# A change to a kernel

A Trainium2 kernel in Tile. Each change is traced through the code before it is run; then its result is given, and at the end why.

## The reference

~~~python
import numpy as np
import jax
import jax.numpy as jnp
def _softmax(x, axis=-1):
    return jax.nn.softmax(x, axis=axis)
def _gelu(x):
    return jax.nn.gelu(x, approximate=True)
def _silu(x):
    return jax.nn.silu(x)
def _sigmoid(x):
    return jax.nn.sigmoid(x)
def _layernorm(x, axis=-1, eps=1e-05):
    m = jnp.mean(x, axis=axis, keepdims=True)
    v = jnp.var(x, axis=axis, keepdims=True)
    return (x - m) / jnp.sqrt(v + eps)
def _scatter_add(tgt, idx, src, axis=0):
    return tgt.at[idx].add(src)
def _segment_sum(src, seg, n):
    return jax.ops.segment_sum(src, seg, n)
kernel_name = 'mk_pixart_seq_d1_seqx_r4_8f379d'
def setup_inputs(seed: int=0):
    np.random.seed(seed)
    _w = jnp.asarray
    def _rec_inputs():
        import jax
        import jax.numpy as jnp
        _rk = jax.random.key(seed)
        x = -0.0003929 + 0.9999 * jax.random.normal(jax.random.fold_in(_rk, 1), (8, 512, 256), jnp.float32)
        _lenS = 512 - jax.random.randint(jax.random.fold_in(_rk, 7), (8,), 0, max(1, 512 // 4) + 1, jnp.int32)
        _lenS2 = 64 - jax.random.randint(jax.random.fold_in(_rk, 8), (8,), 0, max(1, 64 // 4) + 1, jnp.int32)
        cond_1024 = 0.00782532 + 1.00527 * jax.random.normal(jax.random.fold_in(_rk, 11), (8, 256), jnp.float32)
        _ctx_1024P = jax.random.normal(jax.random.fold_in(_rk, 12), (8, 16, 256), jnp.float32)
        _ctx_1024c = jax.random.dirichlet(jax.random.fold_in(_rk, 512), 0.3 * jnp.ones((16,), jnp.float32), (8, 64))
        _ctx_1024t = jnp.einsum('bsk,bkd->bsd', _ctx_1024c, _ctx_1024P)
        _ctx_1024t = _ctx_1024t * jax.lax.rsqrt(jnp.mean(jnp.square(_ctx_1024t)) + 1e-12) * 0.953939
        ctx_1024 = -0.000761806 + 0.999296 * (_ctx_1024t + 0.3 * jax.random.normal(jax.random.fold_in(_rk, 612), (8, 64, 256), jnp.float32))
        return (x, cond_1024, ctx_1024)
    x, cond_1024, ctx_1024 = _rec_inputs()
    def _L0_xcond_setup():
        import jax, jax.numpy as jnp
        import numpy as np
        H = 256
        RH = 2 * H
        E = 3
        B, T, P = (8, 512, 64)
        LN_EPS = 1e-05
        def _layer_norm(x, gamma, beta):
            mu = jnp.mean(x, axis=-1, keepdims=True)
            var = jnp.mean(jnp.square(x - mu), axis=-1, keepdims=True)
            return (x - mu) * jax.lax.rsqrt(var + LN_EPS) * gamma + beta
        key = jax.random.key(seed)
        ks = jax.random.split(key, 24)
        s = lambda fan_in: 1.0 / np.sqrt(fan_in)
        inp = {'mix_hidden_states': jax.random.normal(ks[0], (B, T, H), jnp.float32), 'global_anchor': jax.random.normal(ks[1], (B, H), jnp.float32), 'prototype_bank': jax.random.normal(ks[2], (B, P, H), jnp.float32), 'ln_gamma': jnp.ones((H,), jnp.float32), 'ln_beta': jnp.zeros((H,), jnp.float32), 'Wq': jax.random.normal(ks[3], (H, H), jnp.float32) * s(H), 'Wk': jax.random.normal(ks[4], (H, H), jnp.float32) * s(H), 'Wv': jax.random.normal(ks[5], (H, H), jnp.float32) * s(H), 'router_W': jax.random.normal(ks[6], (3 * H, E), jnp.float32) * s(3 * H), 'router_b': jnp.zeros((E,), jnp.float32), 'e_w1': jax.random.normal(ks[7], (E, 3 * H, RH), jnp.float32) * s(3 * H), 'e_b1': jnp.zeros((E, RH), jnp.float32), 'e_w2': jax.random.normal(ks[8], (E, RH, H), jnp.float32) * s(RH), 'e_b2': jnp.zeros((E, H), jnp.float32), 'gate_w1': jax.random.normal(ks[9], (3 * H, H), jnp.float32) * s(3 * H), 'gate_b1': jnp.zeros((H,), jnp.float32), 'gate_w2': jax.random.normal(ks[10], (H, H), jnp.float32) * s(H), 'gate_b2': jnp.zeros((H,), jnp.float32), 'out_w': jax.random.normal(ks[11], (H, H), jnp.float32) * s(H), 'out_b': jnp.zeros((H,), jnp.float32)}
        return inp
    _L0_xcond_all = _L0_xcond_setup()
    _L0_xcond_in = {k: v for k, v in _L0_xcond_all.items() if k in ('ln_gamma', 'ln_beta', 'Wq', 'Wk', 'Wv', 'router_W', 'router_b', 'e_w1', 'e_b1', 'e_w2', 'e_b2', 'gate_w1', 'gate_b1', 'gate_w2', 'gate_b2', 'out_w', 'out_b')}
    del _L0_xcond_all
    return {'x': x, 'cond_1024': cond_1024, 'ctx_1024': ctx_1024, 'L0_xcond_ln_gamma': _L0_xcond_in['ln_gamma'], 'L0_xcond_ln_beta': _L0_xcond_in['ln_beta'], 'L0_xcond_Wq': _L0_xcond_in['Wq'], 'L0_xcond_Wk': _L0_xcond_in['Wk'], 'L0_xcond_Wv': _L0_xcond_in['Wv'], 'L0_xcond_router_W': _L0_xcond_in['router_W'], 'L0_xcond_router_b': _L0_xcond_in['router_b'], 'L0_xcond_e_w1': _L0_xcond_in['e_w1'], 'L0_xcond_e_b1': _L0_xcond_in['e_b1'], 'L0_xcond_e_w2': _L0_xcond_in['e_w2'], 'L0_xcond_e_b2': _L0_xcond_in['e_b2'], 'L0_xcond_gate_w1': _L0_xcond_in['gate_w1'], 'L0_xcond_gate_b1': _L0_xcond_in['gate_b1'], 'L0_xcond_gate_w2': _L0_xcond_in['gate_w2'], 'L0_xcond_gate_b2': _L0_xcond_in['gate_b2'], 'L0_xcond_out_w': _L0_xcond_in['out_w'], 'L0_xcond_out_b': _L0_xcond_in['out_b']}
def reference(x, cond_1024, ctx_1024, L0_xcond_ln_gamma, L0_xcond_ln_beta, L0_xcond_Wq, L0_xcond_Wk, L0_xcond_Wv, L0_xcond_router_W, L0_xcond_router_b, L0_xcond_e_w1, L0_xcond_e_b1, L0_xcond_e_w2, L0_xcond_e_b2, L0_xcond_gate_w1, L0_xcond_gate_b1, L0_xcond_gate_w2, L0_xcond_gate_b2, L0_xcond_out_w, L0_xcond_out_b):
    import jax
    import jax.numpy as jnp
    def _L0_xcond_ref(mix_hidden_states, global_anchor, prototype_bank, ln_gamma, ln_beta, Wq, Wk, Wv, router_W, router_b, e_w1, e_b1, e_w2, e_b2, gate_w1, gate_b1, gate_w2, gate_b2, out_w, out_b):
        import jax, jax.numpy as jnp
        import numpy as np
        H = 256
        RH = 2 * H
        E = 3
        B, T, P = (8, 512, 64)
        LN_EPS = 1e-05
        def _layer_norm(x, gamma, beta):
            mu = jnp.mean(x, axis=-1, keepdims=True)
            var = jnp.mean(jnp.square(x - mu), axis=-1, keepdims=True)
            return (x - mu) * jax.lax.rsqrt(var + LN_EPS) * gamma + beta
        x = mix_hidden_states
        nx = _layer_norm(x, ln_gamma, ln_beta)
        q = nx @ Wq
        k = prototype_bank @ Wk
        v = prototype_bank @ Wv
        scores = jnp.einsum('bth,bph->btp', q, k) * H ** (-0.5)
        weights = jax.nn.softmax(scores, axis=-1)
        evidence = jnp.einsum('btp,bph->bth', weights, v)
        anchor = jnp.broadcast_to(global_anchor[:, None, :], nx.shape)
        combined = jnp.concatenate([nx, evidence, anchor], axis=-1)
        router_logits = combined @ router_W + router_b
        router_probs = jax.nn.softmax(router_logits, axis=-1)
        h = jax.nn.silu(jnp.einsum('btc,ecr->bter', combined, e_w1) + e_b1)
        expert_out = jnp.einsum('bter,erh->bteh', h, e_w2) + e_b2
        routed = jnp.sum(expert_out * router_probs[..., None], axis=-2)
        g = jax.nn.sigmoid(jax.nn.silu(combined @ gate_w1 + gate_b1) @ gate_w2 + gate_b2)
        refined_delta = g * (routed @ out_w + out_b)
        return x + refined_delta
    x = _L0_xcond_ref(x, cond_1024, ctx_1024, L0_xcond_ln_gamma, L0_xcond_ln_beta, L0_xcond_Wq, L0_xcond_Wk, L0_xcond_Wv, L0_xcond_router_W, L0_xcond_router_b, L0_xcond_e_w1, L0_xcond_e_b1, L0_xcond_e_w2, L0_xcond_e_b2, L0_xcond_gate_w1, L0_xcond_gate_b1, L0_xcond_gate_w2, L0_xcond_gate_b2, L0_xcond_out_w, L0_xcond_out_b)
    return x
_drawn_inputs = setup_inputs
def setup_inputs(seed=0):
    import zlib
    import numpy as np
    out = dict(_drawn_inputs(seed))
    spreads = {'L0_xcond_ln_gamma': (1.0, 0.2),
     'L0_xcond_ln_beta': (0.0, 0.622),
     'L0_xcond_router_b': (0.0, 0.8),
     'L0_xcond_e_b1': (0.0, 0.41),
     'L0_xcond_e_b2': (0.0, 0.1),
     'L0_xcond_gate_b1': (0.0, 0.8),
     'L0_xcond_gate_b2': (0.0, 0.8),
     'L0_xcond_out_b': (0.0, 0.1)}
    factors = {}
    for name, (base, spread) in spreads.items():
        noise = np.random.default_rng([zlib.crc32(name.encode()), seed]).standard_normal(out[name].shape)
        drawn = base * np.exp(spread * noise) if base else spread * noise
        out[name] = jnp.asarray(drawn.astype(out[name].dtype))
    for name, factor in factors.items():
        out[name] = (out[name] * factor).astype(out[name].dtype)
    return out
~~~

## The kernel

This version passes the check below. Parts that the changes do not touch are left out, as marked.

~~~python
from contextlib import ExitStack
import concourse.bass as bass
import concourse.tile as tile
from concourse import mybir
from concourse.masks import make_identity
from concourse._compat import with_exitstack
F32 = mybir.dt.float32
AF = mybir.ActivationFunctionType
ALU = mybir.AluOpType
AX = mybir.AxisListType
PSUM = bass.MemoryType.PSUM
@with_exitstack
# ... lines 13 to 36 left out
):
    nc = tc.nc
    P = 128
    B, T, H = x.shape
    CT = context.shape[1]
    E, C3, RH = e_w1.shape
    KH = H // P
    NT = T // P
    RC = RH // P
# ... lines 46 to 49 left out
    ED = E - 1
    NP = B // 2
    LN_EPS = 1e-5
    SCALE = float(H) ** -0.5
    const = ctx.enter_context(tc.tile_pool(name="const", bufs=1))
    dram = ctx.enter_context(tc.tile_pool(name="dram", bufs=2, space=bass.MemoryType.DRAM))
    setup = ctx.enter_context(tc.tile_pool(name="setup", bufs=2))
    xpool = ctx.enter_context(tc.tile_pool(name="xpool", bufs=2))
    npool = ctx.enter_context(tc.tile_pool(name="npool", bufs=2))
    work = ctx.enter_context(tc.tile_pool(name="work", bufs=2))
    hpool = ctx.enter_context(tc.tile_pool(name="hpool", bufs=1))
# ... lines 61 to 63 left out
    def bank(i, name):
        ps = psum.tile([P, 512], F32, tag=f"b{i}", name=name)
        bank_of[ps.name] = i
        return ps
    def spares(*banks):
        spare[:] = banks
    def misc(name):
# ... lines 71 to 78 stand in the diff
    behind_t = const.tile([P, 1], F32, tag="behind_t", name="behind_t")
    def gpsimd_behind(column):
        nc.gpsimd.tensor_copy(behind_t, column)
# ... lines 82 to 84 left out
    TB = 32
    NH = T // 2
    NJ = NH // TB
    SIDES = [(i, h) for i in range(2) for h in range(2)]
# ... lines 89 to 92 left out
        lo = h * NH + a * P
# ... lines 94 to 102 left out
    def load_x_blocks(b):
        S["xb", b] = xpool.tile([P, KH, T], F32, tag="xb", name=f"xb_{b}")
        load_blocks([S["xb", b][:, k, :] for k in range(KH)], x[b], 5 if b == B - 2 else 0)
    def rows_of(w):
# ... lines 107 to 126 stand in the diff
    rw, rw2, m0, rw_all, gamma_all = (
        scr[:, NL : NL + 3 * KH * E].rearrange("p (k e) -> p k e", e=E),
        scr[:, NL + P : NL + P + KH * TB].rearrange("p (k e) -> p k e", e=TB),
        scr[:, NL + 2 * P : NL + 2 * P + KH * B],
        scr[:, NL + 4 * P : NL + 4 * P + H * E].rearrange("p (d e) -> p d e", e=E),
# ... lines 132 to 141 left out
    for src, n in (
        (e_b1.rearrange("e (c p) -> (e c) p", p=P), NE),
        (gate_b1.rearrange("(c p) -> c p", p=P), KH),
        (ln_gamma.rearrange("(c p) -> c p", p=P), KH),
        (ln_beta.rearrange("(c p) -> c p", p=P), KH),
        (gate_b2.rearrange("(c p) -> c p", p=P), KH),
# ... lines 148 to 168 left out
    S1, S2, S4 = range(3)
    def load_first(g, part):
        src, n = (e_w1[g], RH) if g < E else (gate_w1, H)
        lo = part * KH
# ... lines 173 to 178 left out
        src = e_w1[g] if g < E else gate_w1
        nc.sync.dma_start(wa[g], rows_of(src[anchor, :]))
    def combine(a, sums, add):
        (a11, a12), (a21, a22) = a
        s1, s2, s4 = sums
# ... lines 184 to 209 left out
    QB = 32
# ... lines 211 to 229 left out
        for _ in range(n):
# ... lines 231 to 272 left out
        ps = bank(1, "ps_kq").rearrange("p (m n) -> p m n", n=H)
# ... lines 274 to 282 left out
        ps = bank(1 - m, f"ps_m_{m}")
# ... lines 284 to 290 left out
        first = m0[:, m * B : (m + 1) * B]
# ... lines 292 to 299 left out
        ps = bank(1, "ps_rb")
# ... lines 301 to 309 left out
        dst = rrow.rearrange("e (i j) -> e j i", i=2)
        src = ps[:ED, :B].rearrange("e (j i) -> e j i", i=2)
        nc.scalar.activation(dst, src, AF.Identity, bias=rb_c[:, 0:1])
# ... lines 313 to 323 left out
    def spread_router_bias():
        for i in range(2):
            nc.gpsimd.dma_start(
                rbias[row_half(i), :, :].rearrange("p j e -> p (j e)"),
                rbd[i].rearrange("j e -> (j e)").partition_broadcast(CT),
            )
# ... lines 330 to 343 stand in the diff
    abias = const.tile([P, NCH, B], F32, tag="abias", name="abias")
    ar = {}
    def turned(ps, rows_of_k, weights, first):
# ... lines 347 to 355 left out
        ps = bank(3, "ps_ar_e")[:, : KH * QB]
# ... lines 357 to 360 left out
        ps = bank(7, "ps_ar")
# ... lines 362 to 364 left out
        blocks = work.tile([P, KH, T], F32, tag="xg", name="ar_blocks", bufs=1)[:, 0, :]
# ... lines 366 to 370 left out
    def anchor_columns(g):
        n = RC if g < E else KH
        cs = slice(g * RC, g * RC + n)
        nc.vector.tensor_tensor(
            abias[:, cs, :],
            ar[g].rearrange("p (c b) -> p c b", b=QB)[:, :, :B],
            b1_c[:, cs].unsqueeze(2).to_broadcast([P, n, B]),
            ALU.add,
# ... lines 379 to 384 stand in the diff
    ow_sb = const.tile([P, KH, H], F32, tag="ow_sb", name="ow_sb")
    gw2_sb = const.tile([P, KH, H], F32, tag="gw2_sb", name="gw2_sb")
    gw2s = const.tile([P, 3, P], F32, tag="gw2s", name="gw2s")
    w2 = {}
    def load_blocks(dst, src, halved=0):
        for k, plane in enumerate(dst):
            for i in range(P // TB):
                lo = k * P + i * TB
                n = NH if k * (P // TB) + i < halved else T
                for t in range(0, T, n):
                    nc.sync.dma_start(
                        plane[i * TB : (i + 1) * TB, t : t + n].rearrange("r (j c) -> r j c", c=TB),
# ... lines 397 to 412 stand in the diff
        if u == 0:
            w2["T"] = [
                work.tile([P, T], F32, tag="r22", name="w2T_0", bufs=1),
                work.tile([P, 2, NJ, TB], F32, tag="w", name="w2T_1", bufs=1).rearrange(
# ... lines 417 to 423 left out
    def second_layer(u):
        e, i = u // 2, 2 * (u % 2)
        ps = bank((4, 6, 7, 3)[u % 4], f"ps_w2o_{u}")
        for d in range(2):
            for k in range(KH):
                c = k * H + d * P
                nc.tensor.matmul(
                    ps[:, d * H : (d + 1) * H], w2["T"][u % 2][:, c : c + P], ow_sb[:, k, :],
                    start=(k == 0), stop=(k == KH - 1),
                )
        c = e * RC + i
# ... lines 435 to 440 stand in the diff
            [[a[:, :, k, i, :] for k in range(2)] for i in range(2)],
            [w2s[:, s, e * RC // 2 : (e + 1) * RC // 2, :] for s in (S1, S2, S4)],
# ... lines 443 to 451 left out
    S = {}
# ... lines 453 to 502 left out
        sums = lg[:, 2, a * NT : (a + 1) * NT]
# ... lines 504 to 524 left out
        xg = work.tile([P, KH, T], F32, tag="xg", name=f"xg_{b}", bufs=1)
# ... lines 526 to 528 left out
        xg = S.pop(("xg", b))
# ... lines 530 to 534 left out
    def combine_x(j, engine, ts=range(4)):
        b11, b21, b12, b22 = (S["nxT", 2 * j + i][:, k, :] for i in range(2) for k in range(KH))
        if 0 in ts:
            S["T", j] = work.tile([P, 3, T], F32, tag="T", name=f"T_{j}", bufs=1)
        t1, t2, t4 = (S["T", j][:, i, :] for i in range(3))
        t3 = b12
        for i, (dst, p, q) in enumerate(((t1, b12, b11), (t2, b22, t1), (t3, b22, b12), (t4, b21, t2))):
# ... lines 542 to 544 left out
        ps = misc(f"ps_s_{j}")
# ... lines 546 to 557 left out
        ps = S.pop(("ps_s", j))
# ... lines 559 to 636 left out
    def spread_probabilities(j):
        n = E * NJ
        prT = work.tile([P, TB], F32, tag="prT", name=f"prT_{j}", bufs=1)
        nc.vector.transpose(prT, pr)
        pd = dram.tile([len(SIDES), E * NH], F32, tag="pd", name=f"pd_{j}")
        for q, (i, h) in enumerate(SIDES):
# ... lines 643 to 654 stand in the diff
        if ("vw", j) not in S and j > JS:
            S["vw", j] = w1[:, KH, :]
        elif ("vw", j) not in S:
            S["vw", j] = work.tile([P, R0 + ED], F32, tag="vw", name=f"vw_{j}", bufs=1)
        n0, n1 = (g * RH, (g + 1) * RH) if g < E else (G0, R0 + ED)
        vw = S["vw", j][:, n0:n1]
        ps = misc(f"ps_vw_{j}_{g}")[:, : n1 - n0]
# ... lines 662 to 676 left out
    JS = NP - 2
# ... lines 678 to 711 left out
        ((b11, b12), (b21, b22)), ts = block_columns(part)
        t1, t2, t4 = (t.rearrange("p k b c -> p k (b c)") if len(t.shape) > 3 else t for t in ts)
        dst, p, m = ((t1, b12, b11), (t2, b22, t1), (b12, b22, b12), (t4, b21, t2))[n]
# ... lines 715 to 717 left out
    def late_product(part, n, ps, start=False):
        ((b11, b12), (b21, b22)), ts = block_columns(part)
        t1, t2, t4 = (t.rearrange("p k b c -> p k (b c)") if len(t.shape) > 3 else t for t in ts)
# ... lines 721 to 724 left out
        first, second = S["vw", JS], w1[:, KH, :]
# ... lines 726 to 755 left out
    U, Z, Y = {}, {}, {}
    last_half, finished = {}, {}
    def product(ps, lhsT, rhs, start=False):
        return nc.tensor.matmul(ps, lhsT, rhs, start=start, stop=True, skip_group_check=not start)
# ... lines 760 to 783 left out
    def silu(j, n, i, d, src=None):
        c = 2 * GROUPS[n] + d
        h = chunk(n, i, d)
        nc.scalar.activation(
            h, h if src is None else src, AF.Silu, bias=abias[:, c, 2 * j + i : 2 * j + i + 1]
        )
    def add(n, i, d, part):
        h = chunk(n, i, d)
# ... lines 792 to 797 stand in the diff
        return nx_operands(j, n, which)[1:]
    def nx_operands(j, n, which):
        q = GROUPS[n]
        c = 2 * q
        A, Bx, T_ = S["nxT", 2 * j], S["nxT", 2 * j + 1], S["T", j]
        def a(k, d):
            return w1[:, k, (c + d) * P : (c + d + 1) * P]
        dst, lhsT, rhs = {
            1: (U, a(0, 0), A[:, 0, :]),
            2: (Y, a(1, 0), A[:, 1, :]),
            3: (Z, ws[:, S4, q, :], Bx[:, 1, :]),
            4: (U, a(1, 1), T_[:, 2, :]),
            5: (Z, ws[:, S1, q, :], T_[:, 0, :]),
# ... lines 811 to 816 left out
    def weigh_chunk(j, m, i, d):
        q = GROUPS[m]
        if d is None:
            b12 = hidden(j, q, 0, 1)
# ... lines 821 to 827 stand in the diff
            for step in steps.get(point, ()):
                step()
        for i in range(2):
            for k in range(KH):
                S["hg", i, k] = hpool.tile([P, T], F32, tag=f"hg{i}{k}", name=f"hg_{2 * j + i}_{k}")
# ... lines 833 to 849 left out
    SLOTS = (
# ... lines 851 to 905 left out
        "P3.6 P4.6 | df.5 s01.5 w00.6",
        "P3.4 P4.4 | s01.6 a10.6",
    )
# ... lines 909 to 915 stand in the diff
        "U.2": 1, "Y.3": 3, "Y.1": 2, "U.3": 0, "Z.3": 4, "U.4": 5, "Y.4": 2, "U.6": 3,
        "Z.6": 6, "U.5": 1, "Z.5": 4, "Z.4": 7, "Y.5": 2, "Y.6": 0,
    }
    ORDER_3 = (
# ... lines 920 to 945 left out
        "P4.6t/0 P4.4b/1 df.6 P4.6t/1 P4.3b/0 U.6/0 w11.6 P4.3b/1 U.6/1 V.4/0 df.3 P4.5t/1 "
        "s01.3 V.4/1 P4.4t/0 w11.4 P4.6b/0 s01.5 P4.4t/1 P4.6b/1 w01.3 "
    )
    LATE_3 = (
# ... lines 950 to 955 stand in the diff
        "I2.2": 1, "I3.1": 3, "Z.5": 0, "Y.1": 2, "U.5": 5, "Y.2": 6, "Z.4": 0, "X.1": 2,
        "X.2": 6, "I2.1": 1, "U.3": 2, "I3.2": 6, "U.4": 3, "Y.3": 0, "Y.5": 4, "Z.6": 1,
        "U.6": 6, "X.5": 7, "Y.4": 4, "Y.6": 0, "X.3": 7, "X.4": 1, "X.6": 0,
    }
    SLOTS_0 = (
# ... lines 961 to 1013 left out
        "U.5 P3.5 | w11.5",
        "P4.5 P4.6 | lg1.0 lg1.1",
        "P3.5 P4.4 | s01.6 lg1.2 lg1.3",
# ... lines 1017 to 1030 stand in the diff
        "Y.6": 4, "Z.6": 5, "Y.5": 6, "Z.5": 0,
    }
    def half_layers(j):
        slots, late, home = (SLOTS, LATE, HOME) if j else (SLOTS_0, LATE_0, HOME_0)
# ... lines 1035 to 1061 left out
        b0 = 2 * j + 2
# ... lines 1063 to 1092 left out
        def step(token):
# ... lines 1094 to 1127 left out
            elif kind == "s01":
                silu(j, n, 0, 1, U[n])
                read_bank(U[n])
# ... lines 1131 to 1139 stand in the diff
                half(token, k)
            for token in steps.split():
                step(token)
# ... lines 1143 to 1148 left out
    TOP, BOTTOM = row_half(0), row_half(1)
    LOW, HIGH = slice(0, NH), slice(NH, T)
    def inner_tiles():
        first, second = (xpool.tile([P, NT, H], F32, tag="x", name=f"inner_{i}") for i in range(2))
        first, second = (t.rearrange("p t h -> p (t h)") for t in (first, second))
# ... lines 1154 to 1168 left out
        add = nc.vector.tensor_tensor
        for p, step in steps:
# ... lines 1171 to 1195 left out
        x2, x3 = (S["nxT", 2 * j + i][:, 1, :] if ("nxT", 2 * j + i) in S else None for i in range(2))
        c1, c2, c3 = S["in"]
        sub = lambda dst, p, q: nc.vector.tensor_tensor(dst, p, q, ALU.subtract)
        todo = {
            "x1": lambda: nc.scalar.copy(c2[TOP, LOW], x2[BOTTOM, HIGH]),
            "x2": lambda: nc.scalar.copy(c1[BOTTOM, LOW], c1[TOP, HIGH]),
            "x3": lambda: nc.scalar.copy(c1[BOTTOM, HIGH], c2[TOP, HIGH]),
            "x4": lambda: nc.scalar.copy(c3[TOP], x3[BOTTOM, HIGH]),
            "d1": lambda: sub(c1[TOP, LOW], x2[TOP, HIGH], x2[TOP, LOW]),
# ... lines 1205 to 1212 left out
        for step in steps:
# ... lines 1214 to 1218 left out
        def a(v):
            q = 2 * m + v
            return w1[:, 1, 2 * q * P : (2 * q + 1) * P] if p == 2 else ws[:, S4, q, :]
# ... lines 1222 to 1231 left out
    def last_half_layers(j):
# ... lines 1233 to 1245 left out
        banks = {"U.0": U[0], "Z.0": Z[0], "Y.0": Y[0]}
# ... lines 1247 to 1250 left out
        def read(key):
            read_bank(banks[key])
            return banks[key]
# ... lines 1254 to 1288 left out
        def quarters(p, m):
            return S["h", p - 2, m].rearrange("p r (a t) -> p (r a) t", t=NH)
        def step(token):
# ... lines 1292 to 1327 left out
            elif kind[0] == "a":
                role = {"a00": "Y", "a11": "U", "a10": "Z"}[kind]
                add(n, int(kind[1]), int(kind[2]), read(f"{role}.{n}"))
            else:
# ... lines 1332 to 1340 stand in the diff
    gate_sums = {}
    def gate_differences(j, steps=range(4)):
        (b11, b12), (b21, b22) = [[S["hg", i, k] for i in range(2)] for k in range(2)]
        if 0 in steps:
            gate_sums[j] = [
                work.tile([P, T], F32, tag=tag, name=f"g_{name}_{j}", bufs=n)
                for name, tag, n in (("t2", "r21", 1), ("t3", "yb", 2), ("t4", "yb", 2))
            ]
        t2, t3, t4 = gate_sums[j]
        todo = ((b12, b12, b11), (t2, b22, b12), (t3, t2, b11), (t4, b21, t2))
        for n in steps:
            dst, p, m = todo[n]
# ... lines 1353 to 1358 stand in the diff
        hg = [[S["hg", i, k] for i in range(2)] for k in range(2)]
        (b11, b12), (b21, b22) = hg
        gw = [[gw2_sb[:, k, i * P : (i + 1) * P] for k in range(2)] for i in range(2)]
        def scratch_x(tag):
            return work.tile([P, T], F32, tag=tag, name=f"g_{tag}_{j}", bufs=1)
        def gate(k, i, src, part=None):
            if part is not None:
                nc.vector.tensor_tensor(hg[k][i], src, part, ALU.add)
                src = hg[k][i]
            nc.scalar.activation(hg[k][i], src, AF.Sigmoid, bias=gb2_c[:, k : k + 1])
        t2, t3, t4 = gate_sums.pop(j)
        g1, g2, g22 = scratch_x("r11"), scratch_x("r12"), scratch_x("r22")
# ... lines 1371 to 1377 stand in the diff
        run("first")
        spares(6, 7, 4)
        product(y, gw[0][1], b21, start=True)
        product(u, gw2s[:, S2, :], t2)
# ... lines 1382 to 1388 left out
        run("values")
        product(u, gw[1][0], t3)
        gate(1, 1, g22, u)
        run("begin")
# ... lines 1393 to 1399 stand in the diff
            for q in range(NQ):
# ... lines 1401 to 1406 stand in the diff
                d, p, m = (
                    S["h", ii, e].rearrange("p (q k) t -> p q k t", k=2)[:, :, kk, :]
                    for kk, ii in ((k, i), (k2, i2), (k3, i3))
                )
                nc.vector.tensor_tensor(d, p, m, ALU.subtract)
# ... lines 1412 to 1423 stand in the diff
            nc.vector.tensor_tensor(r, r, ps, ALU.add)
        def store(yb, i, row, ts, queues):
            rows_out = out[2 * j + row, ts, :].rearrange("(j r) c -> r j c", r=TB)
            for m in range(P // TB):
                lo = i * P + m * TB
                queues[m % len(queues)].dma_start(
                    rows_out[:, :, lo : lo + TB],
# ... lines 1431 to 1442 stand in the diff
            nc.vector.transpose(yb, xb)
            nc.vector.tensor_tensor(r, r, S["hg", row, i], ALU.mult)
            nc.vector.tensor_tensor(r, r, yb, ALU.add)
        def gated(ps, i, row, ts):
            g = S["hg", row, i][:, ts]
            nc.vector.tensor_tensor(g, ps, g, ALU.mult)
            return g
        def finish_late(r, ps, i, row):
            g = gated(ps, i, row, slice(0, T))
# ... lines 1452 to 1457 stand in the diff
        ug = u
        u, y, z = (bank(i, f"ps_{n}2_{j}") for i, n in ((1, "u"), (3, "y"), (5, "z")))
        experts(u, lambda q: a(q, 0, 0), 0, 0, start=True)
        product(ug, gw[1][1], t4)
        gate(1, 0, ug)
        keep(r11, u)
# ... lines 1464 to 1490 stand in the diff
            rest = work.tile([P, 2, NT, P], F32, tag="xg", name="rest", bufs=1)
            for n, part in enumerate((S["hg", 0, 0], r)):
                pt = misc(f"pt_rest_{n}")
                for t in range(NT):
                    ts = slice(t * P, (t + 1) * P)
# ... lines 1496 to 1512 left out
        rest = turn_rest(r11)
# ... lines 1514 to 1518 left out
        y = work.tile([P, NT, P], F32, tag="yb", name="y_rows")
        for t in range(NT):
            finish_rows(y[:, t, :], rest, tokens[t], t, nc.sync if t % 2 else nc.scalar)
    with tc.manual_schedule(engines=None):
# ... lines 1523 to 1528 left out
        for dst, src in late_rows:
# ... lines 1530 to 1606 left out
        late = []
        for j in range(NP):
            within, between = {}, {}
            def put(where, n, step, *args):
                where.setdefault(n, []).append(lambda: step(*args))
# ... lines 1612 to 1631 left out
            elif j == JS:
                first, second, third, fourth = late_values(1, (6, 5, 7))
                put(within, 1, first)
                put(within, 5, second)
                put(within, 6, lambda third=third: third()())
                put(within, 7, fourth)
# ... lines 1638 to 1645 stand in the diff
                    put(between, "third", inner_weights, ((3, 3), (3, 4)))
                    put(between, "P1", inner_x, j + 1, ("x1",))
                put(between, "begin", transpose_blocks, b0)
# ... lines 1649 to 1673 stand in the diff
                    put(between, "P5", lambda: late[0]())
                put(between, "P7", softmax, j + 1)
                if j + 1 < JS:
# ... lines 1677 to 1686 stand in the diff
_INS = ["x", "cond_1024", "ctx_1024"] + [
    "L0_xcond_" + n
# ... lines 1689 to 1714 left out
~~~

## The check

Each version is built for the chip and then run in the instruction-level simulator with its race detector on. The run must end, and the outputs must be finite and agree with the reference within bounds. A version can fail by a data race, a semaphore race, a deadlock, NaN or inf, wrong values, a read of memory that it has not written, or a refusal by the build. The simulator fills memory that was never written with NaN and refuses most reads of bytes that still belong to an earlier tile. Tile gives a tile its slot at its first write; tiles of one tag take their slots in the order in which the code first writes them, while other ready work may be reordered; a deadlock over slots is found when the kernel is built.

## Change 1, to the kernel above

~~~diff
--- before.py
+++ after.py
@@ -71,8 +71,8 @@
         spare.append(spare.pop(0))
         return bank(spare[-1], name)
     spares(4, 6, 7, 5)
-    def h_tile(i, g, name):
-        return hpool.tile([P, RC, T], F32, tag=f"h{i}{g}", name=name)
+    def h_tile(i, name):
+        return hpool.tile([P, E, RC, T], F32, tag=f"h{i}", name=name)
     ident = const.tile([P, P], F32, tag="ident", name="ident")
     eps_t = const.tile([P, 1], F32, tag="eps_t", name="eps_t")
     warm_t = const.tile([P, 1], F32, tag="warm_t", name="warm_t")
@@ -107,20 +107,21 @@
         return w.rearrange("(k p) n -> p k n", p=P)
     NX = B * CT // P
     HK = KH * RH
-    def scratch(i, g, name):
-        return h_tile(i, g, name).rearrange("p r t -> p (r t)")
+    scr_tiles = [h_tile(i, f"scr_{i}") for i in range(2)]
+    def scratch(i, g):
+        return scr_tiles[i][:, g].rearrange("p r t -> p (r t)")
     def by_k(flat, n):
         return flat.rearrange("p (k n) -> p k n", n=n)
-    scr = scratch(1, 2, "scr_ctx")
+    scr = scratch(1, 2)
     ctx_sb, ctxT = by_k(scr[:, :HK], H), by_k(scr[:, HK:], B * CT)
-    scr = scratch(1, 1, "scr_w")
+    scr = scratch(1, 1)
     wk_sb, wq_sb, wqT, wv_sb = (by_k(scr[:, i * KH * H : (i + 1) * KH * H], H) for i in range(4))
-    scr = scratch(0, 2, "scr_k")
+    scr = scratch(0, 2)
     wkT, wkqT = (by_k(scr[:, i * KH * H : (i + 1) * KH * H], H) for i in range(2))
     rrow = scr[:ED, HK : HK + B]
-    scr = scratch(0, 0, "scr_wa0")
+    scr = scratch(0, 0)
     wa = {0: by_k(scr[:, :HK], RH), E: by_k(scr[:, HK : HK + KH * H], H)}
-    scr = scratch(1, 0, "scr_small")
+    scr = scratch(1, 0)
     rows = scr[:, P : 2 * P]
     zeros = nc.const_aps.tensor(0.0, [P, P])
     NL = 2 * P + H
@@ -330,14 +331,14 @@
     def store_router_rows(j):
         S["vrd", j] = dram.tile([2, ED, CT], F32, tag="vrd", name=f"vrd_{j}")
         for i in range(2):
-            nc.gpsimd.dma_start(
+            (nc.sync if j else nc.gpsimd).dma_start(
                 S["vrd", j][i].rearrange("e c -> c e"), S["vw", j][row_half(i), R0:]
             )
     def spread_router_rows(j):
         vrd = S.pop(("vrd", j))
         S["vr", j] = work.tile([P, ED, 2, TB], F32, tag="vr", name=f"vr_{j}", bufs=1)
         for i in range(2):
-            nc.gpsimd.dma_start(
+            (nc.sync if j else nc.gpsimd).dma_start(
                 S["vr", j][row_half(i), :, :, :].rearrange("p e g c -> p (e g c)"),
                 vrd[i].rearrange("e c -> (e c)").partition_broadcast(CT),
             )
@@ -379,6 +380,8 @@
         )
     w2o = const.tile([P, NE, H], F32, tag="w2o", name="w2o")
     w2s = const.tile([P, 3, NE // 2, P], F32, tag="w2s", name="w2s")
+    HC = P // 2
+    wsub = const.tile([P, 2, 3, E, HC], F32, tag="wsub", name="wsub")
     b2o = const.tile([P, KH, E], F32, tag="b2o", name="b2o")
     b2T = const.tile([P, KH, QB], F32, tag="b2T", name="b2T")
     nc.gpsimd.memset(b2T, 0.0)
@@ -397,16 +400,15 @@
                         src[t : t + n, lo : lo + TB].rearrange("(j r) c -> r j c", r=TB),
                     )
     def late_scratch():
-        scr = scratch(1, 1, "scr_wa")
+        scr = scratch(1, 1)
         wa[1], wa[2] = by_k(scr[:, :HK], RH), by_k(scr[:, HK:], RH)
     def load_second(e):
         if e + 1 < E:
             block = xpool.tile([P, KH, RH], F32, tag="xb", name=f"w2_{e}")
             w2[e] = [block[:, k, :] for k in range(KH)]
         else:
-            w2[e] = [
-                work.tile([P, RH], F32, tag=tag, name=f"w2_{e}_{tag}", bufs=1) for tag in ("r11", "r12")
-            ]
+            block = wsub.rearrange("p a s e c -> p (a s e c)")
+            w2[e] = [block[:, k * RH : (k + 1) * RH] for k in range(KH)]
         load_blocks(w2[e], e_w2[e])
     def transpose_second(u):
         e, i = u // 2, 2 * (u % 2)
@@ -435,6 +437,68 @@
         nc.scalar.copy(w2o[:, c : c + 2, :].rearrange("p c n -> p (c n)"), ps)
         if i:
             combine_second(e)
+        if u == 2 * E - 1:
+            for p in SPLIT:
+                combine_sub(p)
+    SPLIT = (2, 4)
+    def combine_sub(p):
+        (a11, a12), (a21, a22) = sub_weights(p)
+        s1, s2, s4 = sub_sums(p)
+        add = nc.gpsimd.tensor_tensor
+        add(s1, a21, a22, ALU.add)
+        add(s2, s1, a11, ALU.subtract)
+        add(a21, a21, a11, ALU.subtract)
+        add(s4, s2, a12, ALU.subtract)
+        for a in (s2, a11):
+            nc.gpsimd.tensor_scalar_mul(a, a, -1.0)
+    def restore_sub(p):
+        (a11, _), (a21, _) = sub_weights(p)
+        nc.gpsimd.tensor_scalar_mul(a11, a11, -1.0)
+        nc.gpsimd.tensor_tensor(a21, a21, a11, ALU.add)
+    def sub_weights(p):
+        lo = P if p == 4 else 0
+        w = w2o[:, 1::2, lo : lo + P].rearrange("p (e v) c -> p v e c", v=2)
+        return [[w[:, v, :, i * HC : (i + 1) * HC] for v in range(2)] for i in sub_rows(p)]
+    def sub_rows(p):
+        return (1, 0) if p == 4 else (0, 1)
+    def sub_sums(p):
+        return [wsub[:, SPLIT.index(p), s] for s in (S1, S2, S4)]
+    def sub_blocks(j, p):
+        i, k = (1, 0) if p == 4 else (0, 1)
+        return [
+            [S["h", i][:, :, 2 * v + k, t * NH : (t + 1) * NH] for t in range(2)] for v in range(2)
+        ]
+    def sub_temps(j):
+        def pieces(flat):
+            return [by_e(flat[:, n * E * NH : (n + 1) * E * NH]) for n in range(2)]
+        if j == JS:
+            tail = pieces(S["vw", j])
+        else:
+            tail = [
+                by_e(xpool.tile([P, NT, H], F32, tag="x", name=f"sub_{j}_{n}").rearrange("p t h -> p (t h)")[:, : E * NH])
+                for n in range(2)
+            ]
+        held = work.tile([P, 2 * ED * T], F32, tag="pb", name=f"sub_{j}", bufs=1)
+        S["sub", j] = {2: pieces(held), 4: tail}
+    def by_e(flat):
+        return flat.rearrange("p (e t) -> p e t", t=NH)
+    def sub_step(j, p, n):
+        (b11, b12), (b21, b22) = sub_blocks(j, p)
+        t1, t2 = S["sub", j][p]
+        dst, src = {0: (t1, b12), 1: (t1, b11), 5: (t2, b22), 2: (t2, t1), 3: (b12, b22), 4: (b21, t2)}[n]
+        if n in (0, 5):
+            nc.sync.dma_start(dst, src)
+        else:
+            nc.gpsimd.dma_start(dst, src, accum_op=ALU.add)
+    def sub_operands(j, p, n):
+        (a11, a12), (a21, a22) = sub_weights(p)
+        s1, s2, s4 = sub_sums(p)
+        (b11, b12), (b21, b22) = sub_blocks(j, p)
+        t1, t2 = S["sub", j][p]
+        return {
+            1: (a11, b11), 2: (a12, b21), 3: (s4, b22), 4: (a22, b21),
+            5: (s1, t1), 6: (s2, t2), 7: (a21, b12),
+        }[n]
     def combine_second(e):
         a = w2o[:, e * RC : (e + 1) * RC, :].rearrange("p (q k) (i c) -> p q k i c", k=2, i=2)
         combine(
@@ -643,12 +707,19 @@
             nc.gpsimd.dma_start(
                 pd[q].rearrange("(n c) -> n c", c=TB), prT[q * TB : q * TB + n, :]
             )
-        S["pb", j] = work.tile([P, 2, 2, E, NH], F32, tag="pb", name=f"pb_{j}", bufs=1)
+        first = [work.tile([P, T], F32, tag=f"r1{i + 1}", name=f"pb0_{j}_{i}", bufs=1) for i in range(2)]
+        rest = work.tile([P, 2, 2, ED, NH], F32, tag="pb", name=f"pb_{j}", bufs=1)
+        for i in range(2):
+            nc.gpsimd.dma_start(by_side(first[i]), pd[2 * i : 2 * i + 2, :NH].partition_broadcast(P))
         for i in range(2):
             nc.gpsimd.dma_start(
-                S["pb", j][:, i].rearrange("p h e t -> p h (e t)"),
-                pd[2 * i : 2 * i + 2].partition_broadcast(P),
-            )
+                rest[:, i].rearrange("p h e t -> p h (e t)"),
+                pd[2 * i : 2 * i + 2, NH:].partition_broadcast(P),
+            )
+        S["pb", j] = first, rest
+    def probabilities(j, i, e):
+        first, rest = S["pb", j]
+        return rest[:, i, :, e - 1, :] if e else by_side(first[i])
     def by_side(flat):
         return flat.rearrange("p (h t) -> p h t", h=2)
     def value_weights(j, g, copy=nc.scalar.copy, whole=True):
@@ -792,6 +863,11 @@
         nc.vector.tensor_tensor(h, h, part, ALU.add)
     def keep_part(n, i, d, part):
         nc.scalar.copy(chunk(n, i, d), part)
+    def hidden_tiles(j):
+        for i in range(2):
+            S["h", i] = h_tile(i, f"h_{2 * j + i}")
+            for e in range(E):
+                S["h", i, e] = S["h", i][:, e]
     def hidden(j, q, k, i):
         return S["h", i, 2 * q // RC][:, (2 * q + k) % RC, :]
     def nx_factors(j, n, which):
@@ -821,7 +897,15 @@
             nc.vector.tensor_tensor(b12, b12, hidden(j, q, 0, 0), ALU.subtract)
         else:
             h = by_side(hidden(j, q, d, i))
-            nc.vector.tensor_tensor(h, h, S["pb", j][:, i, :, 2 * q // RC, :], ALU.mult)
+            p = probabilities(j, i, 2 * q // RC)
+            if j == NP - 1 or not d or i:
+                nc.vector.tensor_tensor(h, h, p, ALU.mult)
+                return
+            for t in range(2):
+                if t == q % 2:
+                    nc.vector.scalar_tensor_tensor(h[:, t, :], h[:, t, :], -1.0, p[:, t, :], ALU.mult, ALU.mult)
+                else:
+                    nc.vector.tensor_tensor(h[:, t, :], h[:, t, :], p[:, t, :], ALU.mult)
     def gate_layer(j, steps):
         n = 0
         def run(point):
@@ -909,7 +993,8 @@
     LATE = (
         "s01.4 a10.4",
         "s10.6 s10.4",
-        "w01.5 w01.6 w01.4 w10.6 w10.4 df.6 df.4",
+        "w10.6 w10.4 df.6 df.4",
+        "w01.5 w01.6 w01.4",
     )
     HOME = {
         "U.0": 0, "Z.0": 2, "Y.0": 3, "W.0": 1, "Y.2": 4, "Z.2": 5, "U.1": 6, "Z.1": 7,
@@ -950,6 +1035,7 @@
         "",
         "s10.4 s01.4 s01.6",
         "w01.5 w10.4 w01.4 w01.6 df.4",
+        "",
     )
     HOME_3 = {
         "Z.1": 7, "U.1": 4, "Z.3": 5, "I2.0": 6, "I3.0": 1, "U.2": 7, "W.0": 3, "Z.2": 6,
@@ -1017,14 +1103,14 @@
         "P3.6 P4.5 | s01.4 a10.5",
     )
     UNITS_0 = (
-        "s10.5 w01.6 a10.6 s01.5 s10.6",
-        "w01.4",
-        "t2 w10.5",
-        "t3 xb0 xb1 w01.5",
+        "s10.5 a10.6 s01.5",
+        "t2 s10.6",
+        "w10.5",
+        "t3 xb0 xb1",
         "t4",
         "t5 w10.6",
     )
-    LATE_0 = ("", "", "df.1 df.2 df.3 df.4 df.5 df.6")
+    LATE_0 = ("df.1 df.2 df.3 df.4 df.5 df.6", "", "", "w01.4 w01.5 w01.6")
     HOME_0 = {
         "U.0": 0, "Z.0": 2, "Y.0": 3, "W.0": 1, "U.2": 4, "Z.1": 5, "U.1": 6, "Y.1": 7, "Z.2": 1,
         "Y.2": 2, "U.6": 3, "U.3": 7, "Y.3": 0, "U.5": 2, "Z.3": 5, "U.4": 1, "Z.4": 0, "Y.4": 6,
@@ -1131,9 +1217,7 @@
             else:
                 silu(j, n, i, d)
         opened = set()
-        for e in range(E):
-            for i in range(2):
-                S["h", i, e] = h_tile(i, e, f"h_{2 * j + i}_{e}")
+        hidden_tiles(j)
         for slot in slots:
             products, steps = slot.split("|")
             for k, token in enumerate(products.split()):
@@ -1332,9 +1416,7 @@
                 i, d = int(kind[1]), int(kind[2])
                 src = {"s01": "U"}.get(kind) if not n else {"s00": "Y", "s10": "X", "s01": "U"}.get(kind)
                 silu(j, n, i, d, None if src is None else read(f"{src}.{n}"))
-        for e in range(E):
-            for i in range(2):
-                S["h", i, e] = h_tile(i, e, f"h_{2 * j + i}_{e}")
+        hidden_tiles(j)
         for token in ORDER_3.split():
             step(token)
         S["late", j] = [lambda t=tokens: [step(x) for x in t.split()] for tokens in LATE_3]
@@ -1353,6 +1435,9 @@
             nc.vector.tensor_tensor(dst, p, m, ALU.subtract)
     def outputs(j, steps):
         last = j == NP - 1
+        if last:
+            for p in SPLIT:
+                restore_sub(p)
         def run(point):
             for step in steps.get(point, ()):
                 step()
@@ -1371,7 +1456,7 @@
         u, z, y = (bank(i, f"ps_g{n}_{j}") for n, i in (("u", 0), ("z", 2), ("y", 4)))
         product(u, gw[0][0], b11, start=True)
         product(z, gw2s[:, S1, :], b12, start=True)
-        finish, finish_silu, weigh_last = S.pop(("late", j))
+        finish, finish_silu, weigh_last, weigh_more = S.pop(("late", j))
         finish()
         nc.scalar.copy(g1, u)
         nc.scalar.copy(g22, z)
@@ -1393,7 +1478,6 @@
         weigh_last()
         run("gate")
         NQ = NE // 2
-        pb = S["pb", j]
         def a(q, i, k):
             return w2o[:, 2 * q + k, i * P : (i + 1) * P]
         def experts(ps, lhs, k, i, start=False):
@@ -1401,6 +1485,16 @@
                 product(ps, lhs(q), hidden(j, q, k, i), start=start and q == 0)
         def combo(s):
             return lambda q: w2s[:, s, q, :]
+        def fourth_differences():
+            def quarters(k, i, e, at):
+                return S["h", i, e].rearrange("p c (h t) -> p (c h) t", h=2)[:, at, :]
+            for e in range(E):
+                for lo, step, op in ((1, 3, ALU.subtract), (0, 5, ALU.add)):
+                    d, b21 = (
+                        quarters(k, i, e, slice(lo + 2 * k, lo + 2 * k + step + 1, step))
+                        for k, i in ((0, 1), (1, 0))
+                    )
+                    nc.vector.tensor_tensor(d, b21, d, op)
         def subtract(dst, other):
             (k, i), (k2, i2), (k3, i3) = dst, *other
             for e in range(E):
@@ -1412,12 +1506,12 @@
         def bias_sum(role, i, row):
             r = work.tile([P, T], F32, tag=role, name=f"{role}_{j}", bufs=1)
             nc.scalar.activation(
-                by_side(r), pb[:, row, :, 1, :], AF.Identity, bias=b2o[:, i, 0:1],
+                by_side(r), probabilities(j, row, 1), AF.Identity, bias=b2o[:, i, 0:1],
                 scale=b2o[:, i, 1:2],
             )
             for e in range(2, E):
                 nc.vector.scalar_tensor_tensor(
-                    by_side(r), pb[:, row, :, e, :], b2o[:, i, e : e + 1], by_side(r), ALU.mult, ALU.add
+                    by_side(r), probabilities(j, row, e), b2o[:, i, e : e + 1], by_side(r), ALU.mult, ALU.add
                 )
             return r
         def keep(r, ps):
@@ -1431,12 +1525,20 @@
                     yb[m * TB : (m + 1) * TB, ts].rearrange("r (j c) -> r j c", c=TB),
                 )
         def finish(r, ps, i, row):
+            nc.vector.tensor_tensor(r, r, ps, ALU.add)
+            finish_sum(r, i, row)()
+        def weigh_sum(r, i, row):
+            nc.vector.tensor_tensor(r, r, S["hg", row, i], ALU.mult)
+        def finish_sum(r, i, row):
+            weigh_sum(r, i, row)
+            return turn_sum(r, i, row)
+        def turn_sum(r, i, row):
             yb = work.tile([P, T], F32, tag="yb", name=f"yb_{2 * j + row}_{i}")
-            nc.vector.tensor_tensor(r, r, ps, ALU.add)
-            nc.vector.tensor_tensor(r, r, S["hg", row, i], ALU.mult)
             nc.vector.transpose(yb, r)
-            nc.gpsimd.tensor_tensor(yb, yb, S["xb", 2 * j + row][:, i, :], ALU.add)
-            store(yb, i, row, slice(0, T), (nc.sync,))
+            def send():
+                nc.gpsimd.dma_start(yb, S["xb", 2 * j + row][:, i, :], accum_op=ALU.add)
+                store(yb, i, row, slice(0, T), (nc.sync,))
+            return send
         def finish_early(r, i, row):
             xb = S["xb", 2 * j + row][:, i, :]
             yb = work.tile([P, T], F32, tag="yb", name=f"yb_{2 * j + row}_{i}")
@@ -1452,6 +1554,49 @@
             nc.vector.tensor_tensor(r, r, g, ALU.add)
             nc.vector.transpose(g, r)
             store(g, i, row, slice(0, T), (nc.scalar, nc.sync))
+        def split_products(sums, send):
+            chain, banks = (
+                {p: bank(b, f"ps_{name}{p}_{j}") for p, b in zip(SPLIT, bs)}
+                for name, bs in (("chain", (0, 2)), ("split", (5, 4)))
+            )
+            tile_ = work.tile([P, KH, T], F32, tag="xg", name=f"sub_g_{j}", bufs=1)
+            rest = {p: tile_[:, n, :] for n, p in enumerate(SPLIT)}
+            near, far = ({p: (TOP, BOTTOM)[sub_rows(p)[n]] for p in SPLIT} for n in range(2))
+            def home(p, n):
+                if n in (1, 6, 7):
+                    return chain[p][far[p], LOW]
+                return banks[p][far[p] if n == 4 else near[p], HIGH if n in (3, 5) else LOW]
+            def both(n):
+                todo = [(home(p, n), *sub_operands(j, p, n)) for p in SPLIT]
+                for e in range(E):
+                    for ps, lhs, rhs in todo:
+                        product(ps, lhs[:, e, :], rhs[:, e, :], start=n in (1, 2, 4, 5) and e == 0)
+            def read(n, dst, rows, ts):
+                for p in SPLIT:
+                    src, to = home(p, n), dst[p][rows[p], ts]
+                    if ts == slice(0, T):
+                        src, to = src.unsqueeze(1).to_broadcast([HC, 2, NH]), by_side(to)
+                    nc.scalar.copy(to, src)
+            both(1)
+            read(1, rest, near, LOW)
+            both(2)
+            for p in (4, 2):
+                sub_step(j, p, 4)
+            send()
+            run("split")
+            both(6)
+            read(6, rest, near, HIGH)
+            both(5)
+            read(5, banks, far, HIGH)
+            both(7)
+            read(7, rest, far, slice(0, T))
+            both(3)
+            for p in SPLIT:
+                nc.vector.tensor_tensor(sums[p], sums[p], rest[p], ALU.add)
+            run("last")
+            both(4)
+            for p in SPLIT:
+                keep(sums[p], banks[p])
         r11, r22, r12, r21 = (
             bias_sum(f"r{i + 1}{row + 1}", i, row) for i, row in ((0, 0), (1, 1), (0, 1), (1, 0))
         )
@@ -1464,27 +1609,46 @@
         run("P1")
         experts(z, combo(S1), 0, 1, start=True)
         subtract((0, 1), ((1, 1), (0, 1)))
+        weigh_more()
+        if not last:
+            sub_temps(j)
+            for n in (0, 5, 1, 2):
+                sub_step(j, 2, n)
         keep(r22, z)
         run("P8")
         subtract((0, 0), ((0, 1), (0, 0)))
         run("P5")
         experts(u, combo(S2), 0, 1)
         keep(r12, u)
-        gpsimd_behind(r12[:, 0:1])
+        if not last:
+            fourth_differences()
+            if j == JS:
+                (b11, b12), _ = sub_blocks(j, 4)
+                nc.vector.tensor_tensor(S["sub", j][4][0], b12, b11, ALU.add)
+            for n in (5,) if j == JS else (0, 5, 1):
+                sub_step(j, 4, n)
+            run("t1")
+            sub_step(j, 4, 2)
+            for p in SPLIT:
+                sub_step(j, p, 3)
+            run("t2")
+        else:
+            gpsimd_behind(r12[:, 0:1])
         run("P6")
-        if j + 1 < NP:
-            experts(y, lambda q: a(q, 0, 1), 1, 0, start=True)
-            finish(r11, y, 0, 0)
-            run("P2")
-            subtract((0, 1), ((1, 0), (0, 1)))
-            experts(u, lambda q: a(q, 1, 0), 0, 0)
-            finish(r22, u, 1, 1)
-            run("P7")
+        if not last:
             experts(z, combo(S4), 1, 1)
             finish(r12, z, 0, 1)
             run("P3")
-            experts(u, lambda q: a(q, 1, 1), 0, 1)
-            finish(r21, u, 1, 0)
+            experts(u, lambda q: a(q, 1, 0), 0, 0)
+            keep(r21, u)
+            keep(r22, u)
+            send = finish_sum(r22, 1, 1)
+            run("P7")
+            split_products({2: r11, 4: r21}, send)
+            finish_sum(r11, 0, 0)()
+            weigh_sum(r21, 1, 0)
+            run("turn")
+            turn_sum(r21, 1, 0)()
             run("P4")
             return
         def turn_rest(r):
@@ -1638,8 +1802,8 @@
             if j + 1 < NP:
                 b0, b1 = 2 * j + 2, 2 * j + 3
                 if j + 2 < NP:
-                    put(between, "begin", load_x, b0 + 2)
-                    put(between, "begin", load_x, b1 + 2)
+                    put(between, "split", load_x, b0 + 2)
+                    put(between, "last", load_x, b1 + 2)
                 else:
                     put(between, "first", inner_weights, ((3, 1), (2, 1), (2, 2), (2, 4)))
                     put(between, "second", inner_weights, ((3, 2), (2, 3)))
@@ -1649,25 +1813,31 @@
                 put(between, "gate", regroup_x, b1)
                 put(between, "values", value_weights, j + 1, E)
                 put(between, "begin", store_router_rows, j + 1)
-                put(between, "begin", spread_router_rows, j + 1)
+                put(between, "P1", spread_router_rows, j + 1)
                 put(between, "P8", transpose_blocks, b1)
                 if j == JS:
                     put(between, "P8", inner_x, j + 1, ("x4",))
-                    put(between, "P5", inner_x, j + 1, ("d1", "d2", "d3", "d4", "x2", "x3"))
+                    put(between, "P3", inner_x, j + 1, ("d1", "d2", "d3", "d4", "x2", "x3"))
                 if j + 1 == JS:
                     put(between, "P6", lambda: late[1]())
                 put(between, "P6", scores, j + 1)
                 if j + 1 == JS:
                     put(between, "P6", lambda: late.append(late[2]()))
+                if j + 1 < JS:
+                    put(between, "P6", value_weights, j + 1, 2, nc.scalar.copy, False)
+                    put(between, "P3", value_differences, j + 1, 2)
                 put(between, "P6", exponents, j + 1)
                 if j + 1 == JS:
                     put(between, "P6", lambda: late.pop()())
+                    put(between, "P3", lambda: late[3]())
                     for n in range(4):
-                        put(between, "P6", late_difference, 1, n)
-                put(between, "P6", combine_x, j + 1, nc.gpsimd)
-                if j + 1 < JS:
-                    put(between, "P6", value_weights, j + 1, 2)
-                elif j + 1 == JS:
+                        put(between, "P3", late_difference, 1, n)
+                for point, ts in (
+                    (("t2", (0, 1)), ("split", (2, 3))) if j == JS
+                    else (("t1", (0,)), ("t2", (1,)), ("P3", (2,)), ("split", (3,)))
+                ):
+                    put(between, point, combine_x, j + 1, nc.gpsimd, ts)
+                if j + 1 == JS:
                     def late_start():
                         late[:] = late_values(0, (0, 2, 4))
                     put(between, "P1", late_start)
@@ -1677,10 +1847,8 @@
                     put(between, "P7", value_weights, j + 1, 0)
                 put(between, "P7", evidence_logits, j + 1)
                 put(between, "P7", router_logits, j + 1)
-                if j + 1 == JS:
-                    put(between, "P7", lambda: late[3]())
-                put(between, "P3", turn_weights, j + 1)
-                put(between, "P3", router_exp, j + 1)
+                put(between, "turn", turn_weights, j + 1)
+                put(between, "turn", router_exp, j + 1)
             gate_layer(j, within)
             (half_layers if j + 1 < NP else last_half_layers)(j)
             outputs(j, between)
~~~

### Trace

Constants: KH=2, RC=4, NH=256, NE=12, ED=2, NP=4, JS=2, HC=64.

1. Hunks in order.
- `h_tile`, `scratch`: six tags `h{i}{g}` become `h0`, `h1`, [128,3,4,512], bufs=1; all scratch lies in two tiles.
- Router-row DMAs go to `nc.sync` for j>0.
- New const `wsub` [128,2,3,3,64]; `late_scratch` reuses `scr_1`; `w2[2]` moves from r11/r12 into `wsub`.
- New inner Strassen helpers on `w2o`, `wsub`, h tiles, tags `x`, `pb`, and `S["vw", JS]`.
- Probabilities: expert 0 in tags r11/r12, the others in `pb`.
- `hidden_tiles`; `weigh_chunk` negates half of chunk (d=1, i=0).
- LATE lists get a fourth entry; UNITS_0 is reordered.
- `outputs`: `restore_sub`, `fourth_differences`, accumulate-DMA `send`, `split_products` on banks 0, 2, 5, 4 and tag `xg`.
- Schedule: `load_x`, `combine_x`, `inner_x`, `late[3]`, `turn_weights`, `router_exp` move.

2. Space. `wsub` adds 1152×4 = 4608 B; `pb` falls from 12288 to 8192 B; h stays 49152 B. Net +512 B; the total cannot be formed. Fits: `w2[2]` needs 1024 of 1152 floats, `held` 1536 of 2048, an `x` tile 768 of 1024. The `vw` pieces need 1536, which is E·RH.

3. Do the merged h tags deadlock at j=0? The first write of `h_1` now waits for every reader of `scr_1`, `wa[1]` and `wa[2]` included, and `h_0` for `scr_0`. A scratch read placed after a write of `h_0` or `h_1` on the same engine would close a cycle. The lines that place those reads are left out. For j≥1 the last h readers, `both(3)` and `both(4)`, precede `hidden_tiles(j+1)` in the code.

4. Weights. `combine_sub` follows `combine_second(2)` at u=5, so `w2s` is formed from unaltered odd chunks, and the transposes of `w2[2]` have read `wsub` before it is overwritten. With Winograd's S1=a21+a22, S2=S1−a11, S3=a11−a21, S4=a12−S2 the code leaves s1=S1, a21=−S3, s4=−S4 (taken before the negation), s2=−S2, a11=−a11. `w2o[:, 1::2, 0:128]` is `a(q, 0, 1)`, and columns 128:256 are `a(q, 1, 1)`, with q=2e+v. At j=3 `restore_sub` gives a11 back, then a21−a11+a11; `weigh_chunk` does not negate there.

5. Signs in the data. `t == q % 2` negates blocks (v=0,t=0) and (v=1,t=1) of h0's chunks 1 and 3. In `quarters` the index is 2c+t. For `d` (k=0) the slices pick 1,4 and 0,5; for `b21` (k=1) 3,6 and 2,7. Off the diagonal `b21 − d` is the old fourth difference; on it (−b21)+d is its negative. Both p therefore hold −b11, b12, b21, −b22.

6. `sub_step`: t1=b12−b11=T1; t2=−b22+T1=−T2; step 3 gives b12−b22=−T3; step 4 gives b21−T2. Products: (−a11)(−b11)=P1, a12·b21=P2, (−S4)(−b22)=P3, S1·T1=P5, (−S2)(−T2)=P6, (−S3)(−T3)=P7, a22(b21−T2) added as P4. Step 4 is written after `both(2)`, step 3 after steps 0/1 and after `fourth_differences`. At j=2 the vector add replaces steps 0 and 1 for p=4. `weigh_more()` finishes w01.4–6 before the first `sub_step`. Outer P3 reads `hidden(1,1)` and P7 `hidden(0,0)`, which no DMA alters.

7. Assembly. near LOW: rest P1 + bank P2. near HIGH: rest P1+P6, bank P5+P3. far LOW: rest P1+P6+P7, bank P4. far HIGH: the same rest plus the copied P5. These are C11, C12, C21, C22, and all four quarters of `rest` and `banks` are written before the full-tile adds. For p=4, rows (1,0) match near=BOTTOM. Outer sums: r12=P1+P6+P5+P3, r22=P5+P1+P6+P7, r21=P1+P6+P7+P4, r11=P1+P2.

8. Do the start flags lose a sum? The Trainium skill, "PSUM — Partial Sum Buffer", states that a first matmul clears bits, not data, for the bank on the quadrants it writes. `both(5)` clears the near bits after P2 is complete, and P2's data stays. `both(3)` adds onto near HIGH, whose bits P5 set. `both(4)` clears only far quadrants and writes LOW; the ScalarE copy in far HIGH survives and is only read. The chain starts once, at n=1, e=0. Outputs are 64 partitions from 0 or 64, 256 fp32 columns, within one bank.

9. Banks 0, 2, 4, 5. `ug` is last read by `gate(1, 0, ug)`, z (bank 5) by `finish(r12, z, 0, 1)`. At j=1 `late_values(0, (0, 2, 4))` ends with `late[3]` at "P3", before `split_products`. Whether a `misc` tile in bank 4 from "P6" is held until "turn" depends on `value_weights`, whose last lines are left out.

10. Tags `pb`, r11, r12. `held` is first written after four `bias_sum` calls (experts 1, 2) and `weigh_more`, the last readers of `rest`. `nc.scalar.copy(g1, u)` needs `first[0]` released, so groups 4–6 in the late lists must not be expert 0; `GROUPS` is left out. Every token removed from UNITS_0 and LATE reappears, and df.n still follows w10.5 and w10.6.

11. Tag `x`, bufs=2. At j=0,1 both slots hold `sub_j_0` and `sub_j_1` when `load_x` at "split" asks for one. They free after `both(5)` and `both(6)`. Those need TensorE, ScalarE's `read(1)`, and DMAs issued before "split", none behind the load, so no cycle forms. At j=2 `sub_temps` takes no `x` tile and uses `vw`, after `half_layers(2)`.

12. `yb`, `xg`. r12's tile is sent at once; r22's `send()` runs inside `split_products`, before r11 asks for a slot. `xg` is popped at "P8", ahead of `sub_g`.

13. Legality. The Trainium skill, "DMA: Bandwidth & Descriptors", allows accumulation on the GpSimd queue only and warns that it needs the earlier DMA's completion. Every `accum_op` call is `nc.gpsimd`, all in SBUF, and each is a write to a tile whose earlier writer Tile waits for. GpSimd compute touches only `w2o` and `wsub`. The sync DMAs neither cast nor accumulate. Each new vector op has at most one PSUM input.

14. Moved steps. `combine_x` part 2 overwrites nxT's b12 at "P3" or "split", both after `scores` at "P6"; parts 0, 1, 3 keep their order. `late[3]` now precedes `late_difference(1, n)`; those bodies and `value_differences` are left out.

15. Weighing. The printed lines show no certain fault: signs, indices, PSUM bits and slot orders close. Possible faults, in order met: SBUF space (+512 B), a slot deadlock from the merged h tags (step 3) or bank 4 (step 9), all on unseen lines. The riskiest new access is step 4's accumulate into b21, which P2 must read first; `both(2)` standing before `sub_step(j, p, 4)` closes it. The version is expected to pass.

Verdict before the run: it passes the check (chance of passing: 57 in 100).

### Result

The version passed the check.

## Why change 1 passed

A near version gave wrong values:

~~~text
output 0 (8, 512, 256): relative error 1.227e-01 (under 2e-2 is asked for); farthest at (0, 485, 241): 3.1404342651367188 for -0.028407394886016846
~~~

From that version to this one (the hunks that bear on the fault; 12 others are left out):

~~~diff
--- before.py
+++ after.py
@@ -1551,7 +1556,7 @@
             store(g, i, row, slice(0, T), (nc.scalar, nc.sync))
         def split_products(sums, send):
-            chain, fifth, banks = (
+            chain, banks = (
                 {p: bank(b, f"ps_{name}{p}_{j}") for p, b in zip(SPLIT, bs)}
-                for name, bs in (("chain", (0, 2)), ("fifth", (6, 7)), ("split", (5, 4)))
+                for name, bs in (("chain", (0, 2)), ("split", (5, 4)))
             )
             tile_ = work.tile([P, KH, T], F32, tag="xg", name=f"sub_g_{j}", bufs=1)
@@ -1561,7 +1566,5 @@
                 if n in (1, 6, 7):
                     return chain[p][far[p], LOW]
-                if n == 5:
-                    return fifth[p][near[p], LOW]
-                return banks[p][far[p] if n == 4 else near[p], HIGH if n == 3 else LOW]
+                return banks[p][far[p] if n == 4 else near[p], HIGH if n in (3, 5) else LOW]
             def both(n):
                 todo = [(home(p, n), *sub_operands(j, p, n)) for p in SPLIT]
@@ -1580,11 +1583,10 @@
             for p in (4, 2):
                 sub_step(j, p, 4)
+            send()
             run("split")
-            send()
             both(6)
-            read(6, banks, near, HIGH)
+            read(6, rest, near, HIGH)
             both(5)
             read(5, banks, far, HIGH)
-            read(5, rest, near, HIGH)
             both(7)
             read(7, rest, far, slice(0, T))
~~~

The tightest spot is `both(3)`, which has no start flag (`start=n in (1, 2, 4, 5) and e == 0`) and must add into `banks[p][near[p], HIGH]`. The Trainium skill, "PSUM — Partial Sum Buffer", gives the rule: a first matmul clears the written-bits of the whole bank on its quadrants, ScalarE writes leave the bits alone, and a later matmul overwrites where a bit is clear.

`HIGH if n in (3, 5)` keeps this right. P5 reaches that quarter by matmul and sets the bits, so P3 adds. `read(6, rest, near, HIGH)` keeps P1+P6 in SBUF.

The near version sent P5 to `fifth` and seeded the quarter with `read(6, banks, near, HIGH)`. `both(2)` had cleared those bits and set only LOW, so the first matmul of `both(3)` overwrote P1+P6, leaving P5+P3.

The message names no instruction, but it fits. Element (0, 485, 241) is row 0, channel 241 = 128+113, so `r21`, p=4. Partition 113 lies in `near[4]` = BOTTOM, and token 485 lies in HIGH. That is the quarter that lost P1+P6.

The passing version keeps one ScalarE write into PSUM, `read(5, banks, far, HIGH)`. Only `both(4)` follows on those partitions of that bank, it writes LOW, and cleared bits leave data intact. By the skill the near fault would also occur on a chip (not run).

The trace in hindsight. Step 8 decided it: "`both(3)` adds onto near HIGH, whose bits P5 set". Step 15 ranked the accumulate into b21 as the riskiest access; the near run points to that PSUM quarter.

Step 13 is false in "GpSimd compute touches only `w2o` and `wsub`": `combine_x` with `nc.gpsimd` writes `T` and nxT's b12, and `gpsimd_behind` reads `r12`. All are SBUF, so legality stands.

The result settles the space doubt (4608 − 4096 = +512 B) and the slot deadlocks of steps 3 and 9. Steps 3, 9, 10 (`GROUPS`), 12 (`xg` popped at "P8") and 14 rested on left-out lines.

To carry over. When a change shares a PSUM bank among several products and engine copies, check for each matmul without start that must add that a matmul has written its columns and quadrants since the last start there. On trn2 a nonzero ScalarE or VectorE seed is overwritten where the bit is clear.
